# Reordering the attention inner schedule on TensorE, ScalarE and VectorE, moving the first shared-FFN block into the routing steps, and issuing weight and expert loads earlier

A Trainium2 kernel in raw Bass, reviewed for correctness before it was run.

## The reference

~~~python
import numpy as np
import jax
import jax.numpy as jnp
def _softmax(x, axis=-1):
    return jax.nn.softmax(x, axis=axis)
def _gelu(x):
    return jax.nn.gelu(x, approximate=True)
def _silu(x):
    return jax.nn.silu(x)
def _sigmoid(x):
    return jax.nn.sigmoid(x)
def _layernorm(x, axis=-1, eps=1e-05):
    m = jnp.mean(x, axis=axis, keepdims=True)
    v = jnp.var(x, axis=axis, keepdims=True)
    return (x - m) / jnp.sqrt(v + eps)
def _scatter_add(tgt, idx, src, axis=0):
    return tgt.at[idx].add(src)
def _segment_sum(src, seg, n):
    return jax.ops.segment_sum(src, seg, n)
kernel_name = 'mk_flamingo_gated_d1_seqx_r8_1b50e6'
def setup_inputs(seed: int=0):
    np.random.seed(seed)
    _w = jnp.asarray
    def _rec_inputs():
        import jax
        import jax.numpy as jnp
        _rk = jax.random.key(seed)
        x = -0.0005207 + 1.001 * jax.random.normal(jax.random.fold_in(_rk, 1), (32, 64, 256), jnp.float32)
        _lenS = 64 - jax.random.randint(jax.random.fold_in(_rk, 7), (32,), 0, max(1, 64 // 4) + 1, jnp.int32)
        _lenS2 = 64 - jax.random.randint(jax.random.fold_in(_rk, 8), (32,), 0, max(1, 64 // 4) + 1, jnp.int32)
        _ctx_2048P = jax.random.normal(jax.random.fold_in(_rk, 12), (32, 16, 256), jnp.float32)
        _ctx_2048c = jax.random.dirichlet(jax.random.fold_in(_rk, 512), 0.3 * jnp.ones((16,), jnp.float32), (32, 64))
        _ctx_2048t = jnp.einsum('bsk,bkd->bsd', _ctx_2048c, _ctx_2048P)
        _ctx_2048t = _ctx_2048t * jax.lax.rsqrt(jnp.mean(jnp.square(_ctx_2048t)) + 1e-12) * 0.953939
        ctx_2048 = -5.72187e-05 + 0.999849 * (_ctx_2048t + 0.3 * jax.random.normal(jax.random.fold_in(_rk, 612), (32, 64, 256), jnp.float32))
        _validS = jnp.arange(64)[None, :] < _lenS[:, None]
        _validS2 = jnp.arange(64)[None, :] < _lenS2[:, None]
        _causal = jnp.tril(jnp.ones((64, 64), dtype=bool))
        mask_BxSx4224_bf0 = jnp.logical_not(jnp.ones((32, 64, 528), dtype=bool))
        _g = jax.random.normal(jax.random.fold_in(_rk, 9001), (2, 1), jnp.float32)
        _g = jnp.sign(_g) * jnp.maximum(jnp.abs(_g), 1.0) + (_g == 0) * 1.0
        g_xattn = _g[0]
        g_ffn = _g[1]
        return (x, ctx_2048, mask_BxSx4224_bf0, g_xattn, g_ffn)
    x, ctx_2048, mask_BxSx4224_bf0, g_xattn, g_ffn = _rec_inputs()
    def _L0_xattn_setup():
        import jax, jax.numpy as jnp
        import numpy as np
        import math
        DIM = 256
        B, Q_LEN, KV_LEN = (8, 128, 512)
        key = jax.random.key(seed)
        ks = jax.random.split(key, 8)
        x = jax.random.normal(ks[0], (B, Q_LEN, DIM), dtype=jnp.float32)
        mask = jnp.zeros((B, Q_LEN, KV_LEN + Q_LEN), dtype=bool)
        k_cache = jax.random.normal(ks[1], (B, KV_LEN, DIM), dtype=jnp.float32)
        v_cache = jax.random.normal(ks[2], (B, KV_LEN, DIM), dtype=jnp.float32)
        scale = 1.0 / math.sqrt(DIM)
        wq = jax.random.normal(ks[3], (DIM, DIM), dtype=jnp.float32) * scale
        wk = jax.random.normal(ks[4], (DIM, DIM), dtype=jnp.float32) * scale
        wv = jax.random.normal(ks[5], (DIM, DIM), dtype=jnp.float32) * scale
        wo = jax.random.normal(ks[6], (DIM, DIM), dtype=jnp.float32) * scale
        return {'x': x, 'mask': mask, 'k_cache': k_cache, 'v_cache': v_cache, 'wq': wq, 'wk': wk, 'wv': wv, 'wo': wo}
    _L0_xattn_all = _L0_xattn_setup()
    _L0_xattn_in = {k: v for k, v in _L0_xattn_all.items() if k in ('wq', 'wk', 'wv', 'wo')}
    del _L0_xattn_all
    def _L0_ffn_setup():
        import jax, jax.numpy as jnp
        import numpy as np
        B, T, C = (2, 128, 256)
        E, TOPK = (8, 2)
        F_MOE = 176
        F_SHARED = 704
        key = jax.random.key(seed)
        ks = jax.random.split(key, 9)
        s = 0.02
        return {'x': jax.random.normal(ks[0], (B, T, C), dtype=jnp.float32), 'gate_w': jax.random.normal(ks[1], (E, C), dtype=jnp.float32) * s, 'expert_fc1': jax.random.normal(ks[2], (E, F_MOE, C), dtype=jnp.float32) * s, 'expert_fc2': jax.random.normal(ks[3], (E, F_MOE, C), dtype=jnp.float32) * s, 'expert_proj': jax.random.normal(ks[4], (E, C, F_MOE), dtype=jnp.float32) * s, 'shared_fc1': jax.random.normal(ks[5], (F_SHARED, C), dtype=jnp.float32) * s, 'shared_fc2': jax.random.normal(ks[6], (F_SHARED, C), dtype=jnp.float32) * s, 'shared_proj': jax.random.normal(ks[7], (C, F_SHARED), dtype=jnp.float32) * s, 'shared_gate_w': jax.random.normal(ks[8], (1, C), dtype=jnp.float32) * s}
    _L0_ffn_all = _L0_ffn_setup()
    _L0_ffn_in = {k: v for k, v in _L0_ffn_all.items() if k in ('gate_w', 'expert_fc1', 'expert_fc2', 'expert_proj', 'shared_fc1', 'shared_fc2', 'shared_proj', 'shared_gate_w')}
    del _L0_ffn_all
    return {'x': x, 'ctx_2048': ctx_2048, 'mask_BxSx4224_bf0': mask_BxSx4224_bf0, 'g_xattn': g_xattn, 'g_ffn': g_ffn, 'L0_xattn_wq': _L0_xattn_in['wq'], 'L0_xattn_wk': _L0_xattn_in['wk'], 'L0_xattn_wv': _L0_xattn_in['wv'], 'L0_xattn_wo': _L0_xattn_in['wo'], 'L0_ffn_gate_w': _L0_ffn_in['gate_w'], 'L0_ffn_expert_fc1': _L0_ffn_in['expert_fc1'], 'L0_ffn_expert_fc2': _L0_ffn_in['expert_fc2'], 'L0_ffn_expert_proj': _L0_ffn_in['expert_proj'], 'L0_ffn_shared_fc1': _L0_ffn_in['shared_fc1'], 'L0_ffn_shared_fc2': _L0_ffn_in['shared_fc2'], 'L0_ffn_shared_proj': _L0_ffn_in['shared_proj'], 'L0_ffn_shared_gate_w': _L0_ffn_in['shared_gate_w']}
def reference(x, ctx_2048, mask_BxSx4224_bf0, g_xattn, g_ffn, L0_xattn_wq, L0_xattn_wk, L0_xattn_wv, L0_xattn_wo, L0_ffn_gate_w, L0_ffn_expert_fc1, L0_ffn_expert_fc2, L0_ffn_expert_proj, L0_ffn_shared_fc1, L0_ffn_shared_fc2, L0_ffn_shared_proj, L0_ffn_shared_gate_w):
    import jax
    import jax.numpy as jnp
    def _L0_xattn_ref(x, mask, k_cache, v_cache, wq, wk, wv, wo):
        import jax, jax.numpy as jnp
        import numpy as np
        import math
        DIM = 256
        B, Q_LEN, KV_LEN = (8, 128, 512)
        q = jnp.einsum('bsd,ed->bse', x, wq)
        k_new = jnp.einsum('bsd,ed->bse', x, wk)
        v_new = jnp.einsum('bsd,ed->bse', x, wv)
        k = jnp.concatenate([k_cache, k_new], axis=1)
        v = jnp.concatenate([v_cache, v_new], axis=1)
        scale = 1.0 / math.sqrt(q.shape[-1])
        scores = jnp.einsum('bqd,bkd->bqk', q, k) * scale
        attn = jax.nn.softmax(scores, axis=-1)
        out = jnp.einsum('bqk,bkd->bqd', attn, v)
        return jnp.einsum('bqd,ed->bqe', out, wo)
    def _L0_ffn_ref(x, gate_w, expert_fc1, expert_fc2, expert_proj, shared_fc1, shared_fc2, shared_proj, shared_gate_w):
        import jax, jax.numpy as jnp
        import numpy as np
        B, T, C = (2, 128, 256)
        E, TOPK = (8, 2)
        F_MOE = 176
        F_SHARED = 704
        b, t, c = x.shape
        xf = x.reshape(-1, c)
        n = xf.shape[0]
        router = xf @ gate_w.T
        probs = jax.nn.softmax(router.astype(jnp.float32), axis=1).astype(x.dtype)
        top_p, top_i = jax.lax.top_k(probs, TOPK)
        combine = jnp.zeros((n, E), dtype=x.dtype).at[jnp.arange(n)[:, None], top_i].set(top_p)
        h1 = jnp.einsum('nc,efc->enf', xf, expert_fc1)
        h2 = jnp.einsum('nc,efc->enf', xf, expert_fc2)
        h = jax.nn.silu(h1) * h2
        out_e = jnp.einsum('enf,ecf->enc', h, expert_proj)
        y = jnp.einsum('ne,enc->nc', combine, out_e)
        s1 = xf @ shared_fc1.T
        s2 = xf @ shared_fc2.T
        shared = jax.nn.silu(s1) * s2 @ shared_proj.T
        y = y + jax.nn.sigmoid(xf @ shared_gate_w.T) * shared
        return y.reshape(b, t, c)
    x = x + jnp.tanh(g_xattn[0]) * _L0_xattn_ref(_layernorm(x, axis=-1), mask_BxSx4224_bf0, ctx_2048, ctx_2048, L0_xattn_wq, L0_xattn_wk, L0_xattn_wv, L0_xattn_wo)
    x = x + jnp.tanh(g_ffn[0]) * _L0_ffn_ref(_layernorm(x, axis=-1), L0_ffn_gate_w, L0_ffn_expert_fc1, L0_ffn_expert_fc2, L0_ffn_expert_proj, L0_ffn_shared_fc1, L0_ffn_shared_fc2, L0_ffn_shared_proj, L0_ffn_shared_gate_w)
    return x
_drawn_inputs = setup_inputs
def setup_inputs(seed=0):
    import zlib
    import numpy as np
    out = dict(_drawn_inputs(seed))
    spreads = {}
    factors = {'L0_ffn_gate_w': 8.0,
     'L0_ffn_expert_fc1': 8.0,
     'L0_ffn_expert_fc2': 8.0,
     'L0_ffn_expert_proj': 8.0,
     'L0_ffn_shared_fc1': 4.362,
     'L0_ffn_shared_fc2': 4.322,
     'L0_ffn_shared_proj': 4.325,
     'L0_ffn_shared_gate_w': 8.0}
    for name, (base, spread) in spreads.items():
        noise = np.random.default_rng([zlib.crc32(name.encode()), seed]).standard_normal(out[name].shape)
        drawn = base * np.exp(spread * noise) if base else spread * noise
        out[name] = jnp.asarray(drawn.astype(out[name].dtype))
    for name, factor in factors.items():
        out[name] = (out[name] * factor).astype(out[name].dtype)
    return out
~~~

## The kernel before

This version passed the check below.

Parts that the change does not touch are left out, as marked.

~~~python
from contextlib import ExitStack
import concourse.bass as bass
from concourse import mybir
P = 128
N_TOK, D = 2048, 256
KD = D // P
SEQ = 64
CH = 512
N_CH = N_TOK // CH
TPC = CH // P
N_T = N_TOK // P
N_E, TOP = 8, 2
F_E = 176
FH = F_E // 2
F_S = 704
S_FULL = F_S // P
S_REST = F_S - S_FULL * P
S_BLK = S_FULL + 1
EPS = 1e-5
SLOT_TILES = (N_TOK * TOP + N_E * (P - 1)) // P
SLOTS = SLOT_TILES * P
WA_W = 4 * KD * D
SFC_BLKS = 2 * S_FULL + 1
SFC_W = KD * SFC_BLKS * P
SW_W = SFC_W + S_BLK * D
SW_PIECE = SW_W // N_CH
EFC_W = N_E * KD * 2 * F_E
EPJ_W = N_E * 2 * D
E_PER_CH = 5
E_PIECES = 2 * E_PER_CH
E_PIECE = 973
EW_W = E_PIECES * E_PIECE
assert EW_W >= EFC_W + EPJ_W and SW_PIECE * N_CH == SW_W
C_ID = 0
C_HALF = C_ID + P
C_EPS = C_HALF + TPC
C_W = C_EPS + TPC
R_IOTA, R_THR, R_SCAN = 0, N_E * N_T, 2 * N_E * N_T
R_TRI = 3 * N_E * N_T
R_TILE = R_TRI + 2 * P
R_W = R_TILE + SLOT_TILES * N_E
RW_COLS = 72
# ... lines 43 to 46 left out
ALU = mybir.AluOpType
ACT = mybir.ActivationFunctionType
AX_X = mybir.AxisListType.X
def ds(start, size):
    return slice(start, start + size) if isinstance(start, int) else bass.ds(start, size)
NEW, OLD = 0, 1
THREE = ((0, 0), (0, 1), (1, 0))
def ring(base, j, depth=2):
    return base + max(0, j - depth + 1)
def build(nc, x, ctx_t, wa, sw, ew, rw, gates, consts, rconsts, out):
    with ExitStack() as stack:
        def sb(name, shape, dt):
            return stack.enter_context(nc.sbuf_tensor(name, shape, dt))
        def sem(name):
            return stack.enter_context(nc.semaphore(name))
        x2_d = nc.dram_tensor("x2_d", [N_CH, P, TPC, D], F32, kind="Internal").ap()
        z_d = nc.dram_tensor("z_d", [N_T, P, D], F32, kind="Internal").ap()
        xs_d = nc.dram_tensor("xs_d", [SLOTS, D], F32, kind="Internal").ap()
        ys_d = nc.dram_tensor("ys_d", [SLOTS, D], F32, kind="Internal").ap()
        out_t = out.rearrange("(t p) d -> t p d", p=P)
        zs_d = z_d.rearrange("(c j) p d -> c p j d", j=TPC)
        EW = [sb(f"ew_{s}", [P, EW_W], F32R) for s in ("hi", "lo")]
        SW = [sb(f"sw_{s}", [P, SW_W], F32R) for s in ("hi", "lo")]
        XT = [sb(f"xt_{s}", [P, N_CH, KD, CH], F32R) for s in ("hi", "lo")]
        SH = [sb(f"sh_{s}", [P, 2, CH], F32R) for s in ("hi", "lo")]
        RW = [sb(f"router_{s}", [P, KD, RW_COLS], F32R) for s in ("hi", "lo")]
        WA = [e[:, 0:2048].rearrange("p (w k n) -> p w k n", w=4, k=KD) for e in EW]
        WVO = [e[:, 2048:2560].rearrange("p (k n) -> p k n", k=KD) for e in EW]
        KC = [e[:, 2560:4608].rearrange("p (m j x n) -> p m j x n", m=KD, j=TPC, x=2) for e in EW]
        QT = [e[:, 4608:5632].rearrange("p (m n) -> p m n", m=KD) for e in EW]
        XNT = [e[:, 5632:6656].rearrange("p (k n) -> p k n", k=KD) for e in EW]
        VO = [e[:, 6656:8704].rearrange("p (j x n) -> p j x n", j=TPC, x=2) for e in EW]
        PT = [e[:, 8704:9216].rearrange("p (r x n) -> p r x n", r=2, x=2) for e in EW]
        EFC = [e[:, 0:EFC_W] for e in EW]
        EPJ = [e[0:FH, EFC_W:EFC_W + EPJ_W] for e in EW]
        SFC = [s[:, 0:SFC_W].rearrange("p (k b n) -> p k b n", k=KD, b=SFC_BLKS) for s in SW]
        SPJ = [s[:, SFC_W:SW_W].rearrange("p (b n) -> p b n", b=S_BLK) for s in SW]
        EXT = [t[:, 0, :, :].rearrange("p k (r n) -> p r k n", r=4) for t in XT]
        EHT = [t[:, 1, :, :].rearrange("p k (r n) -> p r k n", r=4) for t in XT]
        XN = sb("xn2_all", [P, N_T, D], F32)
        ST = sb("weight_stage", [P, 2, 1024], F32)
        STF = ST[:].rearrange("p r n -> p (r n)")[:, 0:SW_PIECE]
        WK = sb("work", [P, 6400], F32)
        C = sb("consts_sb", [P, C_W], F32)
        RWF = sb("router_f", [P, KD, RW_COLS], F32)
        G = sb("gates_sb", [P, 2], F32)
        TG = sb("tanh_gates", [P, 2], F32)
        XA = WK[:, 0:1024].rearrange("p (j n) -> p j n", j=TPC)
        XB = WK[:, 1024:2048].rearrange("p (j n) -> p j n", j=TPC)
        CR = WK[:, 2048:3072].rearrange("p (k n) -> p k n", k=KD)
        X2N = WK[:, 3072:4096].rearrange("p (j n) -> p j n", j=TPC)
        LGT = WK[0:N_E + 1, 4096:4608]
        PR = WK[:, 4608:5120].rearrange("p (r x s n) -> p r x s n", r=2, x=2, s=2)
        rt = WK[:, 4096:4864].rearrange("p (i n) -> p i n", i=6)
        M = WK[:, 4864:5120].rearrange("p (i n) -> p i n", i=TOP)
        RC = WK[:, 5120:5120 + R_W]
        V8 = WK[:, 6072:6200].rearrange("p (t e) -> p t e", e=N_E)
        I8 = WK[:, 6200:6328].bitcast(U32).rearrange("p (t e) -> p t e", e=N_E)
        STH = WK[:, 0:1024].rearrange("p (r n) -> p r n", r=2)
        SHF = WK[:, 1024:2048].rearrange("p (r n) -> p r n", r=2)
        SX2 = WK[:, 2048:3072].rearrange("p (j n) -> p j n", j=TPC)
        EX = WK[:, 4096:5120].rearrange("p (r n) -> p r n", r=4)
        ETH = WK[:, 5120:5472].rearrange("p (r n) -> p r n", r=2)
        EH = WK[:, 5472:5824].rearrange("p (r n) -> p r n", r=2)
        EY = WK[:, 5824:6336].rearrange("p (r n) -> p r n", r=2)
# ... lines 112 to 121 left out
        LG = sb("logits", [P, N_T, N_E + 1], F32)
        rsm = sb("route_small", [P, 8, N_T], F32)
        POS = sb("slot_of_pair", [P, TOP, N_T], U32)
        WP = sb("weight_of_pair", [P, TOP, N_T], F32)
        GS = sb("shared_gate", [P, N_T], F32)
        EIDF = sb("expert_of_tile_f", [1, SLOT_TILES + 1], F32)
        EID = sb("expert_of_tile", [1, SLOT_TILES + 1], I32)
        ECMP = ST[0:1, 1, 0:SLOT_TILES * N_E]
        B = [stack.enter_context(nc.psum_tensor(f"bank{i}", [P, 512], F32)) for i in range(8)]
        ident = C[:, C_ID:C_ID + P]
        d_const, d_rw, d_x, d_xb, d_ct, d_rc = map(sem, ("d_const", "d_rw", "d_x", "d_xb", "d_ct", "d_rc"))
        d_sw, d_x2, d_xn = map(sem, ("d_sw", "d_x2", "d_xn"))
        d_wa, d_ew = ([sem(f"d_{n}{i}") for i in range(2)] for n in ("wa", "ew"))
        d_zero, d_sc, d_sx2, d_z, d_out = map(sem, ("d_zero", "d_scatter", "d_sx2", "d_z", "d_out"))
        d_ex = [sem(f"d_ex{i}") for i in range(4)]
        d_ey = [sem(f"d_ey{i}") for i in range(2)]
        d_g, d_zl = ([sem(f"d_{n}{i}") for i in range(4)] for n in ("gather", "zload"))
        zeroed, tanh_g, rw_hi, rw_lo = map(sem, ("zeroed", "tanh_g", "rw_hi", "rw_lo"))
        wa_hi, wa_lo, sw_hi, sw_lo, ew_hi, ew_lo = map(
            sem, ("wa_hi", "wa_lo", "sw_hi", "sw_lo", "ew_hi", "ew_lo"))
        p_vo, a_wvo, v_wvo = map(sem, ("p_wvo", "a_wvo", "v_wvo"))
        p_xt, p_qk, p_v, p_sc, p_pt, p_av, p_x2t, p_rt, p_lg = map(
# ... lines 144 to 150 left out
        g_var1, g_rs1, g_var2, g_rs2, g_ct = map(sem, ("g_var1", "g_rs1", "g_var2", "g_rs2", "g_ct"))
        v_r, a_r, p_r, v_pos, v_eid = map(sem, ("v_route", "a_route", "p_route", "v_pos", "v_eid"))
        p_fc, p_pj, a_th, a_hh, v_h, v_hl, v_z = map(
            sem, ("p_fc", "p_pj", "a_th", "a_hh", "v_h", "v_hl", "v_z"))
# ... lines 155 to 159 left out
        LAST = N_CH - 1
        E_LOOP0, E_LOOP_N, E_UNROLL = 4, (SLOT_TILES - 8) // 4, 4
        E_LOOP1 = E_LOOP0 + E_LOOP_N * E_UNROLL
        E_STEPS = SLOT_TILES + 2
# ... lines 164 to 177 left out
        def _(sp):
            sp.dma_start(XA, x[0]).then_inc(d_x, 16)
            for i in range(2):
                sp.dma_start(ST[:, i, :], wa[:, i * 1024:(i + 1) * 1024]).then_inc(d_wa[i], 16)
            sp.dma_start(CR, ctx_t[0]).then_inc(d_ct, 16)
            sp.dma_start(XB, x[0]).then_inc(d_xb, 16)
# ... lines 184 to 191 left out
                                 SH[0][:, 0:1, 0:D].bitcast(F32).broadcast_to([P, SLOT_TILES, D])).then_inc(d_zero, 16)
                if c < LAST:
                    sp.wait_ge(p_xt, 2 * c + 2)
                    sp.dma_start(XA, x[c + 1]).then_inc(d_x, 16)
                    sp.wait_ge(a_ct, c + 1)
                    sp.wait_ge(g_ct, c + 1)
                    sp.dma_start(CR, ctx_t[c + 1]).then_inc(d_ct, 16)
                sp.wait_ge(v_x2, 4 * c + 4)
                sp.dma_start(x2_d[c], XB).then_inc(d_x2, 16)
                sp.wait_ge(v_xn2, 4 * c + 4)
                sp.dma_start(XN[:, c * TPC:(c + 1) * TPC, :], X2N).then_inc(d_xn, 16)
                if c < LAST:
                    sp.wait_ge(d_x2, 16 * c + 16)
                    sp.dma_start(XB, x[c + 1]).then_inc(d_xb, 16)
                    sp.wait_ge(sw_hi, c + 1)
                    sp.wait_ge(sw_lo, c + 1)
                    sp.dma_start(STF, sw[:, (c + 1) * SW_PIECE:(c + 2) * SW_PIECE]).then_inc(d_sw, 16)
            sp.wait_ge(sw_hi, N_CH)
            sp.wait_ge(sw_lo, N_CH)
            sp.wait_ge(p_v, N_T)
            sp.wait_ge(d_x2, 16 * N_CH)
            def load_residual(s):
                sp.wait_ge(d_z, 16 * s)
                sp.dma_start(SX2, x2_d[s]).then_inc(d_sx2, 16)
            def store_sums(s):
                sp.wait_ge(v_z, 4 * s + 4)
                sp.dma_start(zs_d[s], SX2).then_inc(d_z, 16)
            for s in range(2):
                load_residual(s)
                for k in range(E_PER_CH):
                    n = s * E_PER_CH + k
                    if n >= 2:
                        sp.wait_ge(ew_hi, n - 1)
                        sp.wait_ge(ew_lo, n - 1)
                    elif n == 1:
                        sp.wait_ge(v_eid, 1)
                    sp.dma_start(ST[:, n % 2, 0:E_PIECE], ew[:, n * E_PIECE:(n + 1) * E_PIECE]).then_inc(d_ew[n % 2], 16)
                store_sums(s)
            load_residual(2)
            sp.wait_ge(d_sc, 16 * TOP * N_T)
            for i in range(4):
                sp.dma_start(EX[:, i, :], xs_d[i * P:(i + 1) * P, :]).then_inc(d_ex[i], 16)
            def e_step(s, u, m):
                if not isinstance(s, int) or s + 4 < SLOT_TILES:
                    sp.wait_ge(e_xx, s + 1)
                    sp.dma_start(EX[:, u, :], xs_d[ds((s + 4) * P, P), :]).then_inc(d_ex[u], 16)
                if live(s, 2):
                    sp.wait_ge(e_y, s - 1)
                    sp.dma_start(ys_d[ds((s - 2) * P, P), :], EY[:, u % 2, :]).then_inc(d_ey[u % 2], 16)
            e_steps(sp, e_step)
            def load_z(t0, n):
                for t in range(t0, t0 + n):
                    sp.dma_start(Z[:, t % 4, :], z_d[t]).then_inc(d_zl[t % 4], 16)
            def store_out(t0, n):
                for t in range(t0, t0 + n):
                    sp.wait_ge(v_c2, t + 1)
                    sp.dma_start(out_t[t], Z[:, t % 4, :]).then_inc(d_out, 16)
            load_z(0, 4)
            store_sums(2)
            load_residual(3)
            for t in range(0, 12, 4):
                store_out(t, 4)
                sp.wait_ge(d_out, 16 * (t + 4))
                if t + 8 <= 12:
                    load_z(t + 4, 4)
            store_sums(3)
            sp.wait_ge(d_z, 16 * N_CH)
            load_z(12, 4)
            store_out(12, 4)
            sp.wait_ge(d_out, 16 * N_T)
        @block.tensor
        def _(pe):
# ... lines 264 to 276 left out
            def first_norm(c, p):
                at_least(pe, v_pt, 4 * c + p - 1)
                pe.wait_ge(v_xn, 4 * c + 2 * p + 2)
                transposed(XA, p, p_xt)
            def scores(c, j):
                waits = [(0, a_exp, ring(4 * c, j))]
                if j == 0:
# ... lines 284 to 288 left out
            def values(c, j):
# ... lines 290 to 295 left out
                last.then_inc(p_v, 1)
            def probs_t(c, j):
                pe.wait_ge(a_exp, 4 * c + j + 1)
                pe.wait_ge(v_pt, ring(4 * c, j))
# ... lines 300 to 302 left out
                last.then_inc(p_pt, 1)
            def attend(c, j):
                waits = [(0, a_pt, 4 * c + j + 1), (0, v_x2, 4 * c + j - 1),
                         (1, v_v, 4 * c + j + 1), (2, v_pt, 4 * c + j + 1)]
# ... lines 307 to 329 left out
            pe.wait_ge(wa_hi, 2)
            for m in range(KD):
                last = chain(B[4][:, m * D:(m + 1) * D],
                             [(WA[a][:, 2, k, m * P:(m + 1) * P], WA[b][:, 3, k, :]) for k in range(KD) for a, b in THREE],
                             [(1, wa_lo, 2)] if m == 0 else ())
            last.then_inc(p_vo, 1)
            pe.wait_ge(d_const, 16)
            first_norm(0, 0)
            first_norm(0, 1)
            for c in range(N_CH):
                for i in range(4):
                    w, m = i // 2, i % 2
                    waits = [(0, v_qk, 4 * c + i - 1)] if i >= 2 else [(0, v_v, 4 * c)]
                    if i == 0:
                        waits += [(0, a_xt, 2 * c + 2), (1, v_xt, 2 * c + 2)]
                        if c == 0:
                            waits += [(0, wa_hi, 4), (2, wa_lo, 4)]
                    last = chain(B[2 + i % 2][:],
                                 [(WA[a][:, w, k, m * P:(m + 1) * P], XNT[b][:, k, :]) for k in range(KD) for a, b in THREE],
                                 waits)
                    last.then_inc(p_qk, 1)
                if c > 0:
                    second_norm(c - 1)
                elif c == 0:
                    pe.wait_ge(v_wvo, 1)
                    pe.wait_ge(a_wvo, 1)
                scores(c, 0)
                values(c, 0)
                if c > 0:
                    router(c - 1)
                scores(c, 1)
                values(c, 1)
                probs_t(c, 0)
                if c > 0:
                    logits(c - 1)
                scores(c, 2)
                values(c, 2)
                probs_t(c, 1)
                attend(c, 0)
                scores(c, 3)
                values(c, 3)
                probs_t(c, 2)
                attend(c, 1)
                probs_t(c, 3)
                attend(c, 2)
                if c < LAST:
                    first_norm(c + 1, 0)
                attend(c, 3)
                if c < LAST:
                    first_norm(c + 1, 1)
            second_norm(LAST)
            router(LAST)
            logits(LAST)
            def fc(s, j):
                for i in range(2 if j < S_FULL else 1):
                    last = chain(B[2 * (j % 2) + i][:],
                                 [(SFC[a][:, k, 2 * j + i, :], XT[b][:, s, k, :]) for k in range(KD) for a, b in THREE],
                                 [(0, v_h, 6 * s + j - 1)] if i == 0 else ())
                last.then_inc(p_fc, 1)
            def pj(s, j):
                rows = P if j < S_FULL else S_REST
                for t in range(TPC):
                    for n, (a, b) in enumerate(THREE):
                        if t == 0 and n == 0:
                            pe.wait_ge(a_hh, 6 * s + j + 1)
                        if t == 0 and n == 2:
                            pe.wait_ge(v_hl, 6 * s + j + 1)
                        if j == 0 and n == 0 and s > 0:
                            pe.wait_ge(v_z, 4 * s - 3 + t)
                        last = nc.tensor.matmul(B[4 + t][:, 0:D], SH[a][0:rows, j % 2, t * P:(t + 1) * P],
                                                SPJ[b][0:rows, j, :], start=(j == 0 and n == 0),
                                                stop=(j == S_FULL and n == len(THREE) - 1))
# ... lines 402 to 422 left out
            pe.wait_ge(v_z, 8)
            pe.wait_ge(ew_lo, E_PIECES)
            pe.wait_ge(v_eid, 1)
            expert = [pe.alloc_register(f"expert{u}") for u in range(4)]
            def xx(n, w, visit):
# ... lines 428 to 470 left out
        def _(act):
# ... lines 472 to 478 left out
            for w in (2, 3, 0, 1):
                act.wait_ge(d_wa[w // 2], 16)
                src = ST[:, w // 2, (w % 2) * KD * D:(w % 2 + 1) * KD * D].rearrange("p (k n) -> p k n", k=KD)
                if w == 3:
                    act.wait_ge(tanh_g, 17)
# ... lines 484 to 486 left out
            def cached_hi(c):
# ... lines 488 to 490 left out
                copy(KC[0][:, :, :, OLD, :], CR[:].rearrange("p k (j n) -> p k j n", j=TPC)).then_inc(a_ct, 1)
            def v_hi(c, j):
                act.wait_ge(p_v, 4 * c + j + 1)
                act.wait_ge(p_av, 4 * c)
                copy(VO[0][:, j, :, :], B[2 + j % 2][:].rearrange("p (x n) -> p x n", x=2)).then_inc(a_v, 1)
            def exps(c, j):
                act.wait_ge(v_mx, 4 * c + j + 1)
                act.wait_ge(p_pt, ring(4 * c, j))
# ... lines 499 to 504 left out
                last.then_inc(a_exp, 1)
            def probs_hi(c, j):
                act.wait_ge(p_pt, 4 * c + j + 1)
                act.wait_ge(p_av, ring(4 * c, j))
# ... lines 509 to 516 left out
                act.wait_ge(p_lg, c)
                copy(LGT, B[6][0:N_E + 1, :]).then_inc(a_lg, 1)
            def shared_hi(c):
                act.wait_ge(d_sw, 16 * c + 16)
                copy(SW[0][:, c * SW_PIECE:(c + 1) * SW_PIECE], STF).then_inc(sw_hi, 1)
            cached_hi(0)
            for c in range(N_CH):
                act.wait_ge(p_qk, 4 * c)
                for p in range(2):
                    act.wait_ge(p_xt, 2 * c + p + 1)
                    copy(XNT[0][:, :, p * 2 * P:(p + 1) * 2 * P], B[p][:].rearrange("p (k n) -> p k n", k=KD)).then_inc(a_xt, 1)
                if c > 0:
                    cached_hi(c)
                if c == 0:
                    act.wait_ge(p_vo, 1)
                    copy(WVO[0], B[4][:].rearrange("p (k n) -> p k n", k=KD)).then_inc(a_wvo, 1)
                    act.wait_ge(d_rw, 16)
                    copy(RW[0][:], RWF[:]).then_inc(rw_hi, 1)
                for i in range(4):
                    act.wait_ge(p_qk, 4 * c + i + 1)
                    if i < 2:
                        copy(QT[0][:, i, :], B[2 + i % 2][:], scale=D ** -0.5).then_inc(a_qk, 1)
                    else:
                        copy(KC[0][:, i - 2, :, NEW, :], B[2 + i % 2][:].rearrange("p (j n) -> p j n", j=TPC)).then_inc(a_qk, 1)
                if c > 0:
                    second_norm(c - 1)
                    shared_hi(c - 1)
                v_hi(c, 0)
                exps(c, 0)
                v_hi(c, 1)
                exps(c, 1)
                if c > 0:
                    logits(c - 1)
                probs_hi(c, 0)
                v_hi(c, 2)
                exps(c, 2)
                probs_hi(c, 1)
                v_hi(c, 3)
                exps(c, 3)
                probs_hi(c, 2)
                probs_hi(c, 3)
            second_norm(LAST)
            logits(LAST)
            shared_hi(LAST)
            act.wait_ge(v_r, R_SHIFT)
            nc.scalar.activation(rt[:, 1, :], rt[:, 0, :], ACT.Exp).then_inc(a_r, 1)
            nc.scalar.activation(GS[:], LG[:, :, N_E], ACT.Tanh, scale=0.5).then_inc(a_r, 1)
            def s_block(s, j, piece):
                rows = P if j < S_FULL else S_REST
                act.wait_ge(p_fc, 6 * s + j + 1)
                at_least(act, v_h, 6 * s + j - 1)
                nc.scalar.activation(STH[0:rows, j % 2, :], B[2 * (j % 2)][0:rows, :], ACT.Silu).then_inc(a_th, 1)
                act.wait_ge(v_h, 6 * s + j + 1)
                at_least(act, p_pj, 6 * s + j - 1)
                copy(SH[0][0:rows, j % 2, :], SHF[0:rows, j % 2, :]).then_inc(a_hh, 1)
                if piece:
                    n = s * E_PER_CH + j
                    act.wait_ge(d_ew[n % 2], 16 * (n // 2) + 16)
                    copy(EW[0][:, n * E_PIECE:(n + 1) * E_PIECE], ST[:, n % 2, 0:E_PIECE]).then_inc(ew_hi, 1)
            act.wait_ge(d_x2, 16 * N_CH)
            act.wait_ge(d_zero, 16)
            act.wait_ge(p_av, 4 * N_CH)
            for s in range(2):
                for j in range(S_BLK):
                    s_block(s, j, j < E_PER_CH)
            def e_step(s, u, m):
                if live(s, -2):
# ... lines 584 to 604 left out
            for s in (2, 3):
                for j in range(S_BLK):
                    s_block(s, j, False)
        @block.vector
        def _(dve):
# ... lines 610 to 620 left out
            def ln1_apply(c):
                dve.wait_ge(g_rs1, c + 1)
                for j in range(TPC):
                    nc.vector.tensor_scalar(XA[:, j, :], XA[:, j, :], mv1[:, j, 0:1], rs1[:, j:j + 1],
                                            ALU.subtract, ALU.mult).then_inc(v_xn, 1)
            def row_max(c, j):
                dve.wait_ge(p_sc, 4 * c + j + 1)
                for b in range(2):
# ... lines 629 to 631 left out
                last.then_inc(v_mx, 1)
            def v_lo(c, j):
                dve.wait_ge(a_v, 4 * c + j + 1)
                sub(VO[1][:, j, :, :], B[2 + j % 2][:].rearrange("p (x n) -> p x n", x=2), VO[0][:, j, :, :]).then_inc(v_v, 1)
            def probs_lo(c, j):
                dve.wait_ge(a_pt, 4 * c + j + 1)
                sub(PT[1][:, j % 2, :, :], B[j % 2][:, 0:2 * P].rearrange("p (x n) -> p x n", x=2),
# ... lines 639 to 676 left out
            for n, w in enumerate((2, 3, 0, 1)):
                dve.wait_ge(wa_hi, n + 1)
                src = ST[:, w // 2, (w % 2) * KD * D:(w % 2 + 1) * KD * D].rearrange("p (k n) -> p k n", k=KD)
                if w == 3:
                    nc.vector.scalar_tensor_tensor(out=WA[1][:, w, :, :], in0=src, scalar=TG[:, 0:1],
# ... lines 682 to 685 left out
                    sub(WA[1][:, w, :, :], src, WA[0][:, w, :, :]).then_inc(wa_lo, 1)
            for c in range(N_CH):
                for p in range(2):
                    dve.wait_ge(a_xt, 2 * c + p + 1)
                    sub(XNT[1][:, :, p * 2 * P:(p + 1) * 2 * P], B[p][:].rearrange("p (k n) -> p k n", k=KD),
                        XNT[0][:, :, p * 2 * P:(p + 1) * 2 * P]).then_inc(v_xt, 1)
                    if p == 0 and c > 0:
                        ln2_apply(c - 1, 0)
                if c == 0:
                    dve.wait_ge(a_wvo, 1)
                    sub(WVO[1], B[4][:].rearrange("p (k n) -> p k n", k=KD), WVO[0]).then_inc(v_wvo, 1)
                    dve.wait_ge(rw_hi, 1)
                    sub(RW[1][:], RWF[:], RW[0][:]).then_inc(rw_lo, 1)
                for i in range(4):
                    dve.wait_ge(a_qk, 4 * c + i + 1)
                    if i < 2:
                        nc.vector.scalar_tensor_tensor(out=QT[1][:, i, :], in0=B[2 + i % 2][:], scalar=D ** -0.5,
                                                       in1=QT[0][:, i, :].bitcast(F32),
                                                       op0=ALU.mult, op1=ALU.subtract).then_inc(v_qk, 1)
                        if i == 1 and c > 0:
                            ln2_apply(c - 1, 1)
                    else:
                        sub(KC[1][:, i - 2, :, NEW, :], B[2 + i % 2][:].rearrange("p (j n) -> p j n", j=TPC),
                            KC[0][:, i - 2, :, NEW, :]).then_inc(v_qk, 1)
                if c > 0:
                    second_norm(c - 1)
                row_max(c, 0)
                v_lo(c, 0)
                row_max(c, 1)
                v_lo(c, 1)
                probs_lo(c, 0)
                if c > 0:
                    logits(c - 1)
                row_max(c, 2)
                v_lo(c, 2)
                if c < LAST:
                    ln1_stats(c + 1)
                probs_lo(c, 1)
                row_max(c, 3)
                v_lo(c, 3)
                if c < LAST:
                    ln1_apply(c + 1)
                probs_lo(c, 2)
                residual(c, 0)
                residual(c, 1)
                aggregate(c, 0)
                probs_lo(c, 3)
                residual(c, 2)
                residual(c, 3)
                aggregate(c, 1)
            ln2_apply(LAST, 0)
            ln2_apply(LAST, 1)
            second_norm(LAST)
            logits(LAST)
            steps = [0]
            def step(ins):
                steps[0] += 1
                ins.then_inc(v_r, 1)
                dve.wait_ge(v_r, steps[0])
            def te(i):
                return rt[:, i, :].rearrange("p (t e) -> p t e", e=N_E)
            def et(i):
                return rt[:, i, :].rearrange("p (e t) -> p e t", e=N_E)
            def over_e(col):
                return col.unsqueeze(2).broadcast_to([P, N_T, N_E])
            def constants(at):
                return RC[:, at:at + N_E * N_T].rearrange("p (e t) -> p e t", e=N_E)
            def top_two():
                dve.wait_ge(v_lg, N_CH)
                dve.wait_ge(d_rc, 16)
                step(nc.vector.reduce_max(rsm[:, 0, :], LG[:, :, 0:N_E], AX_X))
                step(nc.vector.tensor_tensor(te(0), LG[:, :, 0:N_E], over_e(rsm[:, 0, :]), ALU.subtract))
                assert steps[0] == R_SHIFT
                dve.wait_ge(a_r, 1)
                step(nc.vector.reduce_sum(rsm[:, 1, :], te(1), AX_X))
                step(nc.vector.reciprocal(rsm[:, 2, :], rsm[:, 1, :]))
                step(nc.vector.tensor_tensor(te(0), te(1), over_e(rsm[:, 2, :]), ALU.mult))
                for t in range(N_T):
                    ins = nc.vector.max(V8[:, t, :], te(0)[:, t, :])
                step(ins)
                for t in range(N_T):
                    ins = nc.vector.max_index(I8[:, t, :], V8[:, t, :], te(0)[:, t, :])
                step(ins)
                step(nc.vector.tensor_copy(rsm[:, 3:3 + TOP, :], I8[:, :, 0:TOP].rearrange("p t i -> p i t")))
                for i in range(TOP):
                    step(nc.vector.tensor_tensor(M[:, i, :].rearrange("p (e t) -> p e t", e=N_E), constants(R_IOTA),
                                                 rsm[:, 3 + i, :].unsqueeze(1).broadcast_to([P, N_E, N_T]), ALU.is_equal))
                step(nc.vector.tensor_tensor(rt[:, 4, :], M[:, 0, :], M[:, 1, :], ALU.add))
                assert steps[0] == R_MASK
            def slots():
                dve.wait_ge(p_r, 1)
                step(nc.vector.tensor_copy(rt[:, 2:4, :].rearrange("p i n -> p (i n)"), B[7][:, 0:2 * P]))
                assert steps[0] == R_READ
                step(nc.vector.tensor_tensor_scan(out=rt[:, 1, :], data0=RC[:, R_SCAN:R_SCAN + N_E * N_T], data1=rt[:, 3, :],
                                                  initial=0.0, op0=ALU.mult, op1=ALU.add))
                step(nc.vector.tensor_tensor(rt[:, 2, :], rt[:, 2, :], rt[:, 1, :], ALU.add))
                step(nc.vector.tensor_tensor(rt[:, 2, :], rt[:, 2, :], rt[:, 3, :], ALU.subtract))
                step(nc.vector.tensor_tensor(et(3), et(1)[:, :, N_T - 1:N_T].broadcast_to([P, N_E, N_T]),
                                             constants(R_THR), ALU.is_gt))
                step(nc.vector.reduce_sum(rsm[:, 5, 0:N_E], et(3), AX_X))
                step(nc.vector.tensor_tensor_scan(out=rsm[:, 6, 0:N_E], data0=RC[:, R_SCAN + 1:R_SCAN + 1 + N_E],
                                                  data1=rsm[:, 5, 0:N_E], initial=0.0, op0=ALU.mult, op1=ALU.add))
                step(nc.vector.tensor_tensor(rsm[:, 7, 0:N_E], rsm[:, 6, 0:N_E], rsm[:, 5, 0:N_E], ALU.subtract))
                step(nc.vector.tensor_scalar(rsm[:, 7, 0:N_E], rsm[:, 7, 0:N_E], float(P), None, ALU.mult))
                step(nc.vector.tensor_tensor(et(2), et(2), rsm[:, 7, 0:N_E].unsqueeze(2).broadcast_to([P, N_E, N_T]), ALU.add))
                for i in range(TOP):
                    step(nc.vector.tensor_tensor(rt[:, 3, :], M[:, i, :], rt[:, 2, :], ALU.mult))
                    step(nc.vector.reduce_sum(rsm[:, 3 + i, :], et(3).rearrange("p e t -> p t e"), AX_X))
                nc.vector.tensor_copy(POS[:], rsm[:, 3:3 + TOP, :]).then_inc(v_pos, 1)
                per_tile = ECMP.rearrange("p (i e) -> p i e", e=N_E)
                dve.wait_ge(sw_hi, N_CH)
                dve.wait_ge(sw_lo, N_CH)
                step(nc.vector.tensor_tensor(per_tile, rsm[0:1, 6, 0:N_E].unsqueeze(1).broadcast_to([1, SLOT_TILES, N_E]),
                                             RC[0:1, R_TILE:R_W].rearrange("p (i e) -> p i e", e=N_E), ALU.is_le))
                step(nc.vector.reduce_sum(EIDF[:, 0:SLOT_TILES], per_tile, AX_X))
                step(nc.vector.tensor_scalar(EIDF[:, 0:SLOT_TILES], EIDF[:, 0:SLOT_TILES], float(N_E - 1), None, ALU.min))
                nc.vector.tensor_copy(EID[:, 0:SLOT_TILES], EIDF[:, 0:SLOT_TILES]).then_inc(v_eid, 1)
                step(nc.vector.tensor_scalar(WP[:].rearrange("p i t -> p t i"), V8[:, :, 0:TOP], TG[:, 1:2], None, ALU.mult))
                dve.wait_ge(a_r, 2)
                step(nc.vector.tensor_scalar(GS[:], GS[:], 1.0, 0.5, ALU.add, ALU.mult))
                step(nc.vector.tensor_scalar(GS[:], GS[:], TG[:, 1:2], None, ALU.mult))
            def combine(t):
# ... lines 808 to 810 left out
                nc.vector.scalar_tensor_tensor(out=Z[:, i, :], in0=G1[:, i, :], scalar=WP[:, 0, t:t + 1], in1=Z[:, i, :],
                                               op0=ALU.mult, op1=ALU.add).then_inc(v_c1, 1)
                dve.wait_ge(v_c1, t + 1)
                nc.vector.scalar_tensor_tensor(out=Z[:, i, :], in0=G2[:, i, :], scalar=WP[:, 1, t:t + 1], in1=Z[:, i, :],
                                               op0=ALU.mult, op1=ALU.add).then_inc(v_c2, 1)
            def s_block(s, j):
                rows = P if j < S_FULL else S_REST
                h2 = B[2 * (j % 2) + 1][0:rows, :] if j < S_FULL else B[2 * (j % 2)][S_REST:2 * S_REST, :]
                dve.wait_ge(a_th, 6 * s + j + 1)
                at_least(dve, v_hl, 6 * s + j - 1)
                nc.vector.tensor_tensor(SHF[0:rows, j % 2, :], STH[0:rows, j % 2, :], h2, ALU.mult).then_inc(v_h, 1)
                dve.wait_ge(a_hh, 6 * s + j + 1)
                sub(SH[1][0:rows, j % 2, :], SHF[0:rows, j % 2, :], SH[0][0:rows, j % 2, :]).then_inc(v_hl, 1)
            def expert_weights(n):
                dve.wait_ge(ew_hi, n + 1)
                sub(EW[1][:, n * E_PIECE:(n + 1) * E_PIECE], ST[:, n % 2, 0:E_PIECE], EW[0][:, n * E_PIECE:(n + 1) * E_PIECE])\
                    .then_inc(ew_lo, 1)
            def s_sums(s):
                dve.wait_ge(p_pj, 6 * s + 6)
                dve.wait_ge(d_sx2, 16 * s + 16)
                for t in range(TPC):
                    T = s * TPC + t
                    nc.vector.scalar_tensor_tensor(out=SX2[:, t, :], in0=B[4 + t][:, 0:D], scalar=GS[:, T:T + 1],
                                                   in1=SX2[:, t, :], op0=ALU.mult, op1=ALU.add).then_inc(v_z, 1)
            top_two()
            for s in range(2):
                for j in range(S_BLK):
                    s_block(s, j)
                    if (s, j) == (0, 0):
                        slots()
                    if (s, j) == (1, 0):
                        s_sums(0)
                    if j < E_PER_CH:
                        expert_weights(s * E_PER_CH + j)
            s_sums(1)
            def e_step(s, u, m):
                if live(s, -2):
                    w = (u + 2) % 2
                    dve.wait_ge(e_xh, s + 3)
                    sub(EXT[1][:, w, :, :], B[w][:, 0:D].rearrange("p (k n) -> p k n", k=KD), EXT[0][:, w, :, :]).then_inc(e_xl, 1)
                if live(s, 0):
                    dve.wait_ge(e_th, s + 1)
                    at_least(dve, e_hx, s - 1)
                    nc.vector.tensor_tensor(EH[:, u % 2, :], ETH[:, u % 2, :], B[2 + u % 2][:, F_E:2 * F_E], ALU.mult).then_inc(e_h, 1)
                if live(s, 1):
                    v = (u + 1) % 2
                    dve.wait_ge(e_hh, s)
                    sub(EHT[1][0:FH, v, :, :], B[4 + v][0:FH, 0:D].rearrange("p (m n) -> p m n", m=2), EHT[0][0:FH, v, :, :])\
                        .then_inc(e_hl, 1)
            e_step(-2, 2, -1)
            e_step(-1, 3, -1)
            e_steps(dve, e_step)
            for j in range(S_BLK):
                s_block(2, j)
            for j in range(S_BLK):
                s_block(3, j)
                if j == 0:
                    s_sums(2)
# ... lines 869 to 923 left out
R_SHIFT = 2
R_MASK = R_SHIFT + 3 + 2 + 1 + TOP + 1
R_READ = R_MASK + 1
# ... lines 927 to 929 left out
def layout(inputs):
# ... lines 931 to 952 left out
    epj = a["L0_ffn_expert_proj"].transpose(2, 0, 1).reshape(2, FH, N_E, D).transpose(1, 2, 0, 3)
    ew = np.zeros((P, EW_W), f)
    ew[:, :EFC_W] = efc.reshape(P, EFC_W)
    ew[:FH, EFC_W:EFC_W + EPJ_W] = epj.reshape(FH, EPJ_W)
    rw = np.zeros((P, KD, RW_COLS), f)
    rw[:, :, :N_E + 1] = rows(np.concatenate([a["L0_ffn_gate_w"], a["L0_ffn_shared_gate_w"]], 0))
# ... lines 959 to 965 left out
    rconsts[:, R_THR:R_SCAN] = np.tile(np.arange(N_T) * P, N_E)
    rconsts[:, R_SCAN:R_TRI] = np.tile(np.arange(N_T) > 0, N_E)
    rconsts[:, R_TRI:R_TRI + P] = np.triu(np.ones((P, P)), 1)
    rconsts[:, R_TILE:] = np.repeat(np.arange(SLOT_TILES), N_E)
    arrays = dict(x=x, ctx_t=ctx_t, wa=wa, sw=sw, ew=ew, rw=rw, gates=gates, consts=consts, rconsts=rconsts)
    return {k: np.ascontiguousarray(v) for k, v in arrays.items()}
def kernel(**inputs):
# ... lines 973 to 976 left out
    args = {k: nc.dram_tensor(k + "_dram", v.shape, mybir.dt.from_np(v.dtype), kind="ExternalInput").ap()
            for k, v in arrays.items()}
    out = nc.dram_tensor("out_dram", (N_TOK, D), F32, kind="ExternalOutput").ap()
    build(nc, *(args[k] for k in ("x", "ctx_t", "wa", "sw", "ew", "rw", "gates", "consts", "rconsts")), out)
    r = run_bass_kernel_spmd(nc, [{k + "_dram": v for k, v in arrays.items()}], core_ids=[0])
    return r.results[0]["out_dram"].reshape(N_TOK // SEQ, SEQ, D)
~~~

## The change

The change issues the next tile's score matmuls before the previous tile's value, transpose and attend work, so that softmax on VectorE and ScalarE overlaps TensorE. ScalarE and VectorE are reordered to follow the same skewed schedule. On VectorE the first shared-FFN block runs inside the top-two computation, and the rank result is read out of PSUM before the slot arithmetic, which moves after the second block. The sync queue loads expert-weight pieces past the first residual store and loads the first four expert tiles before the second store.

~~~diff
--- before.py
+++ after.py
@@ -215,23 +215,24 @@
                 sp.dma_start(SX2, x2_d[s]).then_inc(d_sx2, 16)
             def store_sums(s):
                 sp.wait_ge(v_z, 4 * s + 4)
                 sp.dma_start(zs_d[s], SX2).then_inc(d_z, 16)
-            for s in range(2):
-                load_residual(s)
-                for k in range(E_PER_CH):
-                    n = s * E_PER_CH + k
-                    if n >= 2:
-                        sp.wait_ge(ew_hi, n - 1)
-                        sp.wait_ge(ew_lo, n - 1)
-                    elif n == 1:
-                        sp.wait_ge(v_eid, 1)
-                    sp.dma_start(ST[:, n % 2, 0:E_PIECE], ew[:, n * E_PIECE:(n + 1) * E_PIECE]).then_inc(d_ew[n % 2], 16)
-                store_sums(s)
-            load_residual(2)
+            load_residual(0)
+            for n in range(E_PIECES):
+                if n >= 2:
+                    sp.wait_ge(ew_hi, n - 1)
+                    sp.wait_ge(ew_lo, n - 1)
+                elif n == 1:
+                    sp.wait_ge(v_eid, 1)
+                sp.dma_start(ST[:, n % 2, 0:E_PIECE], ew[:, n * E_PIECE:(n + 1) * E_PIECE]).then_inc(d_ew[n % 2], 16)
+                if n == E_PER_CH + 1:
+                    store_sums(0)
+                    load_residual(1)
             sp.wait_ge(d_sc, 16 * TOP * N_T)
             for i in range(4):
                 sp.dma_start(EX[:, i, :], xs_d[i * P:(i + 1) * P, :]).then_inc(d_ex[i], 16)
+            store_sums(1)
+            load_residual(2)
             def e_step(s, u, m):
                 if not isinstance(s, int) or s + 4 < SLOT_TILES:
                     sp.wait_ge(e_xx, s + 1)
                     sp.dma_start(EX[:, u, :], xs_d[ds((s + 4) * P, P), :]).then_inc(d_ex[u], 16)
@@ -353,26 +354,26 @@
                 elif c == 0:
                     pe.wait_ge(v_wvo, 1)
                     pe.wait_ge(a_wvo, 1)
                 scores(c, 0)
+                scores(c, 1)
                 values(c, 0)
                 if c > 0:
                     router(c - 1)
-                scores(c, 1)
+                probs_t(c, 0)
+                scores(c, 2)
                 values(c, 1)
-                probs_t(c, 0)
                 if c > 0:
                     logits(c - 1)
-                scores(c, 2)
+                attend(c, 0)
+                probs_t(c, 1)
+                scores(c, 3)
                 values(c, 2)
-                probs_t(c, 1)
-                attend(c, 0)
-                scores(c, 3)
+                attend(c, 1)
+                probs_t(c, 2)
                 values(c, 3)
-                probs_t(c, 2)
-                attend(c, 1)
+                attend(c, 2)
                 probs_t(c, 3)
-                attend(c, 2)
                 if c < LAST:
                     first_norm(c + 1, 0)
                 attend(c, 3)
                 if c < LAST:
@@ -540,21 +541,21 @@
                         copy(KC[0][:, i - 2, :, NEW, :], B[2 + i % 2][:].rearrange("p (j n) -> p j n", j=TPC)).then_inc(a_qk, 1)
                 if c > 0:
                     second_norm(c - 1)
                     shared_hi(c - 1)
+                exps(c, 0)
+                exps(c, 1)
                 v_hi(c, 0)
-                exps(c, 0)
-                v_hi(c, 1)
-                exps(c, 1)
+                probs_hi(c, 0)
                 if c > 0:
                     logits(c - 1)
-                probs_hi(c, 0)
+                exps(c, 2)
+                v_hi(c, 1)
+                probs_hi(c, 1)
+                exps(c, 3)
                 v_hi(c, 2)
-                exps(c, 2)
-                probs_hi(c, 1)
+                probs_hi(c, 2)
                 v_hi(c, 3)
-                exps(c, 3)
-                probs_hi(c, 2)
                 probs_hi(c, 3)
             second_norm(LAST)
             logits(LAST)
             shared_hi(LAST)
@@ -709,28 +710,28 @@
                             KC[0][:, i - 2, :, NEW, :]).then_inc(v_qk, 1)
                 if c > 0:
                     second_norm(c - 1)
                 row_max(c, 0)
+                row_max(c, 1)
                 v_lo(c, 0)
-                row_max(c, 1)
-                v_lo(c, 1)
                 probs_lo(c, 0)
                 if c > 0:
                     logits(c - 1)
                 row_max(c, 2)
-                v_lo(c, 2)
+                v_lo(c, 1)
                 if c < LAST:
                     ln1_stats(c + 1)
                 probs_lo(c, 1)
                 row_max(c, 3)
-                v_lo(c, 3)
+                v_lo(c, 2)
                 if c < LAST:
                     ln1_apply(c + 1)
                 probs_lo(c, 2)
                 residual(c, 0)
+                v_lo(c, 3)
                 residual(c, 1)
+                probs_lo(c, 3)
                 aggregate(c, 0)
-                probs_lo(c, 3)
                 residual(c, 2)
                 residual(c, 3)
                 aggregate(c, 1)
             ln2_apply(LAST, 0)
@@ -766,17 +767,18 @@
                 for t in range(N_T):
                     ins = nc.vector.max_index(I8[:, t, :], V8[:, t, :], te(0)[:, t, :])
                 step(ins)
                 step(nc.vector.tensor_copy(rsm[:, 3:3 + TOP, :], I8[:, :, 0:TOP].rearrange("p t i -> p i t")))
+                s_block(0, 0)
                 for i in range(TOP):
                     step(nc.vector.tensor_tensor(M[:, i, :].rearrange("p (e t) -> p e t", e=N_E), constants(R_IOTA),
                                                  rsm[:, 3 + i, :].unsqueeze(1).broadcast_to([P, N_E, N_T]), ALU.is_equal))
                 step(nc.vector.tensor_tensor(rt[:, 4, :], M[:, 0, :], M[:, 1, :], ALU.add))
                 assert steps[0] == R_MASK
-            def slots():
                 dve.wait_ge(p_r, 1)
                 step(nc.vector.tensor_copy(rt[:, 2:4, :].rearrange("p i n -> p (i n)"), B[7][:, 0:2 * P]))
                 assert steps[0] == R_READ
+            def slots():
                 step(nc.vector.tensor_tensor_scan(out=rt[:, 1, :], data0=RC[:, R_SCAN:R_SCAN + N_E * N_T], data1=rt[:, 3, :],
                                                   initial=0.0, op0=ALU.mult, op1=ALU.add))
                 step(nc.vector.tensor_tensor(rt[:, 2, :], rt[:, 2, :], rt[:, 1, :], ALU.add))
                 step(nc.vector.tensor_tensor(rt[:, 2, :], rt[:, 2, :], rt[:, 3, :], ALU.subtract))
@@ -834,10 +836,11 @@
                                                    in1=SX2[:, t, :], op0=ALU.mult, op1=ALU.add).then_inc(v_z, 1)
             top_two()
             for s in range(2):
                 for j in range(S_BLK):
-                    s_block(s, j)
-                    if (s, j) == (0, 0):
+                    if (s, j) != (0, 0):
+                        s_block(s, j)
+                    if (s, j) == (0, 1):
                         slots()
                     if (s, j) == (1, 0):
                         s_sums(0)
                     if j < E_PER_CH:
~~~

## The check

The check is the build for the chip, then a run in the instruction-level simulator with its race detector on. The run must end, and the outputs must be finite and agree with the reference within bounds. The ways it can end:

A. it passes
B. a data race: two accesses to the same memory (SBUF, PSUM or DRAM) that nothing orders, a PSUM bank conflict among them
C. a semaphore race: a wait that different increments can meet, or an increment or clear that is not ordered with a wait and can change what the wait sees
D. deadlock or hang: instructions wait on each other for ever, whether the build finds the cycle, the simulator stops, or the run times out
E. NaN or inf turns up in an output or on the way
F. wrong values: finite, but they differ from the reference by more than the check allows
G. a read of memory that was never written or still holds another tile's data, or an access out of bounds
H. the build refuses the kernel: no space, an operand or instruction that the hardware rules do not allow, or a check of the builder such as low-precision accumulation
I. the chip stops the program with an error

## The review, before the run

No computing helper body changes except that the `B[7]` read moves from `slots` into `top_two`, and `top_two` now calls `s_block(0, 0)`. The risk is therefore in order: cycles, and reuse that was protected only by the old program order.

**Deadlock in the attention loop.** Write the chunk base as 4c.
- TensorE runs scores 0 and 1, which need `a_exp` ≥ 4c, then values 0 and `router(c-1)`. `probs_t(c,0)` and scores 2 follow with `a_exp` ≥ 4c+1.
- ScalarE runs `exps` 0 and 1, `v_hi` 0 and `probs_hi` 0. Its `logits(c-1)` needs only the router, so TensorE `logits(c-1)` is released.
- VectorE `row_max(c,2)` then meets p_sc ≥ 4c+3, and `exps(c,2)` follows.
- `probs_t(c,1)` needs `a_exp` ≥ 4c+2, already reached. `probs_lo(c,1)` precedes `row_max(c,3)`, and `probs_hi(c,1)` precedes `exps(c,3)`, so that pair closes.
- Attend 2 needs `v_x2` ≥ 4c+1 (`residual(c,0)`), v_v ≥ 4c+3 and v_pt ≥ 4c+3. All come before `v_lo(c,3)` on VectorE.
- `v_lo(c,3)` needs values 3, which needs only v_v ≥ 4c+2 if values uses the two-bank ring.
- `probs_lo(c,3)` needs `probs_t(c,3)`, which follows attend 2. Attend 3 needs `residual(c,1)`, which comes before `probs_lo(c,3)`.

No cycle was found.

**Ring reuse.**
- `PT`: `probs_hi` waits `p_av` at `ring(4 * c, j)`; safe.
- `PR`: `exps` waits `p_pt`; safe.
- `B[0]`/`B[1]`: `probs_t` waits `v_pt`, and `first_norm(c + 1, 0)` still waits v_pt ≥ 4c+3. `router(c-1)` still precedes `probs_t(c,0)`, so the second-norm transposes have been drained.
- `XNT` and the `OLD` half of `KC`: ScalarE still passes `v_hi(c,3)` before the next chunk overwrites them.

**Router and logits banks.** The router uses `B[6]`. Logits and attend 1 probably share `B[7]`.
- Attend 0 still follows TensorE `logits(c-1)`, which must wait for the `LGT` copy.
- In the printed lines, attend 1's first matmul waits only `a_pt` ≥ 4c+2 and an old `v_x2`, and it no longer follows `probs_t(c,2)`. The new ScalarE order puts `exps(c, 2)` before `probs_hi(c, 1)`. `exps(c,2)` waits for `row_max(c,2)`, which follows VectorE `logits(c-1)`. The read-before-overwrite order survives.

**Routing.** `s_block(0, 0)` makes no `step`, so R_MASK = 11 and R_READ = 12 still satisfy the asserts. `s_block` is defined before `top_two()` is called. The new dependence is that a_th ≥ 1 must arrive before `v_r` reaches `R_MASK`.
- ScalarE needs `R_SHIFT` and p_fc ≥ 1 for that, besides the `d_x2`, `d_zero` and `p_av` waits ahead of its first block.
- It hangs only if the omitted TensorE code places the rank matmul before `fc(0, 0)`. The old schedule hid the rank latency behind this block, which suggests `fc(0, 0)` goes first.
- The earlier `B[7]` read releases pj sooner. VectorE already waited `p_r` before `s_block(0, 1)`, so no requirement is added there.

**`v_eid` and piece 1.** ScalarE increments `a_hh` to 2 before waiting for piece 1. VectorE can therefore finish `s_block(0, 1)`, run `slots()` and release the load. `ECMP` in `ST[0:1, 1, ...]` is still protected by `v_eid`.

**Sync queue.**
- Piece 6 waits for pieces 0 to 4, then `store_sums(0)` waits v_z ≥ 4. VectorE reaches that with piece 5 not yet consumed; no cycle.
- Piece n still waits for n-2 on both consumers.
- `load_residual` still waits `d_z`, so `SX2` is not overwritten in flight.
- `EX` covers WK 4096:5120, which is `rt` and `M`. The `d_sc` wait follows the scatter, which must follow `v_pos`, and no visible code touches `rt` or `M` after that. `V8` and `RC`, still in use, lie at 5120 and above.

Numerics, shapes and layouts are unchanged.

Least trusted: `s_block(0, 0)` ahead of `R_MASK`, because the matching TensorE lines are omitted.

A 81%, B 6%, C 1%, D 8%, E 1%, F 2%, G 1%, H 0%, I 0%.

Forecast: A

## The result

The version passed the check.

## Which parts matter

Each of these was run through the same check:

- the change without its part at lines 219 to 234 (from `for s in range(2):`) of the kernel before: passed the check
- the change without its part at lines 357 to 374 (from `values(c, 0)`) of the kernel before: passed the check
- the change without its part at lines 544 to 715 (from `v_hi(c, 0)`) of the kernel before: failed with a data race ("RaceCondition: Single-core race (core 0) / WRITE(ew_lo) without proper synchronization with prior op WRITE(ew_lo) which is DVE instruction #32, but this WRITE is only synchronized with DVE instructions through #31. / Prior Instruction I-3484 : DVE TensorTensor wait:S[a_v]>=2 out=[dt.float32r@ew_lo_set+7168:[[9730, 128], [1, 512]]] in=[dt.float32@bank3_set:[[512, 128], [1, 512]], dt.float32@ew_hi_set+7168:[[9730, 128], [1, 512]]] op=AluOpType.subtract  update:S[v_v]++1")

## Why

The full change passed. So did the variant that keeps the old sync-queue order, and the variant that keeps the old TensorE order beside the new ScalarE and VectorE orders. The waits name tile numbers through counting semaphores, so more than one interleaving can be legal.

**The run that failed.** The variant without the part at lines 544 to 715 keeps the old VectorE lines `row_max(c, 0)` to `v_lo(c, 1)`. If the later replacement of `v_lo(c, 2)` by `v_lo(c, 1)` stays in, `v_lo(c, 1)` appears twice.

The message fits. `VO` starts at column 6656 with 512 columns per tile, so 7168 is tile 1. Bank 3 is `B[2 + j % 2]` for j = 1, and a_v >= 2 is `4 * c + j + 1` for c = 0. By the message, the first write is VectorE instruction #32, and the later write, which is not printed, is ordered only with VectorE instructions through #31: no wait between the two covers the first.

The full change calls each `v_lo` once per chunk, so `v_v` rises by exactly 4. This run therefore shows a half-applied reorder. It does not test the old ScalarE order alone.

**Attention cycles.**
- `attend` waits `(1, v_v, 4 * c + j + 1)`, and `values(c, j)` stands before `attend(c, j)` on TensorE. Had `attend(c, 2)` been put ahead of `values(c, 2)`, it would wait for `v_lo(c, 2)`, which waits for `v_hi(c, 2)`, which waits for the later values matmul: a hang (not run).
- `exps` waits `p_pt` at `ring(4 * c, j)`, so `exps(c, 2)` needs `probs_t(c, 0)` and `exps(c, 3)` needs `probs_t(c, 1)`. TensorE issues these before scores 2 and 3.
- `attend(c, 2)` needs v_x2 >= 4c+1. On VectorE `residual(c, 0)` now comes before `v_lo(c, 3)`, which preceded it in the old order, and `residual(c, 1)` still comes before `probs_lo(c, 3)`.

**Buffer reuse.** `v_hi` waits `act.wait_ge(p_av, 4 * c)`, so `VO` is not overwritten under the previous chunk's attends. `probs_hi` waits `act.wait_ge(p_av, ring(4 * c, j))`, which protects the two `PT` slots. Neither depended on the old order.

**Piece 1 and the expert ids.** `ECMP` lies in `ST[0:1, 1, ...]`, and the load of piece 1 waits `sp.wait_ge(v_eid, 1)`. `slots()` now runs after `s_block(0, 1)` but before `expert_weights(1)`. ScalarE raises `a_hh` to 2 before it waits for piece 1, so VectorE can finish that block and reach `slots()`.

One block later would hang (not run). VectorE would stand in `expert_weights(1)` waiting for ew_hi >= 2, ScalarE for the load, and the load for `v_eid`, which `slots()` raises later on VectorE.

**Routing counts.** `s_block(0, 0)` adds nothing to `steps`. The copy of the indices is step 8, the two masks are 9 and 10, and their sum is 11, which is `R_MASK`. The `B[7]` read is 12, which is `R_READ`.

**Sync queue.** At n = 6 the queue has needed ew_hi and ew_lo >= 5, not 6. `store_sums(0)` waits v_z >= 4, raised by `s_sums(0)` before `expert_weights(5)`. Piece 7 needs piece 5 consumed, which comes afterwards on VectorE. The early `EX` loads overwrite `rt` and `M`, but `sp.wait_ge(d_sc, 16 * TOP * N_T)` stands before them, and after `v_pos` the visible `slots()` code touches neither.

**Not settled.** No run isolates the routing part or the ScalarE reorder. The TensorE lines for the rank matmul, the GpSimd lines for the scatter and the body of `residual` are not printed, so those links rest on the pass of the whole.

## On a chip

The Trainium skill's PSUM page says that two engines touching one bank and quadrant at the same moment raise an error on the chip, reads against reads included. The new order can change which VectorE and ScalarE reads overlap, and whether the simulator treats two reads that way is not shown. No chip run is shown.

## The review in hindsight

The forecast was right. The deciding steps were the tile-by-tile walk of the three attention queues, and the note that "ScalarE increments `a_hh` to 2 before waiting for piece 1", which rules out a cycle through `v_eid`.

One step is wrong, though harmless: "The earlier `B[7]` read releases pj sooner." In the old code `slots()` ran right after `s_block(0, 0)` and its first lines were the `p_r` wait and the `B[7]` read. In the new code the same read still follows `s_block(0, 0)`, now with three mask steps in between. It was ahead of `s_block(0, 1)` in both versions. So the read did not move forward against the shared blocks; the mask steps moved behind the first block.

The review did not write out that each `v_lo` is called exactly once per chunk. The failed variant points to that count as the property a partial edit breaks.

## What to carry to other kernels

When a change permutes calls on several engines, first list each engine's calls per trip and check that every tile index appears exactly once. In the variant shown here, a tile's split evidently written twice by the same engine, with no wait between that covers the first write, was reported as a data race. Then follow each call's waits to the increments that meet them, and check that no such increment stands, on its own engine, behind work that waits for this call. Where waits count tiles and buffers are guarded by their own semaphores, more than one order can be legal: here the full change and two variants with other orders passed the same check.
